# Raw five-engine kernel for a layer-normed Mamba block gated by a top-2 mixture of experts, software-pipelined over four 512-token chunks

A Trainium2 kernel in raw Bass, reviewed for correctness before it was run.

## The reference

~~~python
import numpy as np
import jax
import jax.numpy as jnp
def _softmax(x, axis=-1):
    return jax.nn.softmax(x, axis=axis)
def _gelu(x):
    return jax.nn.gelu(x, approximate=True)
def _silu(x):
    return jax.nn.silu(x)
def _sigmoid(x):
    return jax.nn.sigmoid(x)
def _layernorm(x, axis=-1, eps=1e-05):
    m = jnp.mean(x, axis=axis, keepdims=True)
    v = jnp.var(x, axis=axis, keepdims=True)
    return (x - m) / jnp.sqrt(v + eps)
def _scatter_add(tgt, idx, src, axis=0):
    return tgt.at[idx].add(src)
def _segment_sum(src, seg, n):
    return jax.ops.segment_sum(src, seg, n)
kernel_name = 'mk_recurrent_d1_jaxref_r8_d6ab42'
def setup_inputs(seed: int=0):
    np.random.seed(seed)
    _w = jnp.asarray
    def _L0_attn_setup():
        import jax, jax.numpy as jnp
        import numpy as np
        B, L, D, DIN, S, R, K = (2, 128, 128, 256, 16, 64, 4)
        key = jax.random.key(seed)
        ks = jax.random.split(key, 8)
        f = lambda k, sh, sc: jax.random.normal(k, sh, jnp.float32) * sc
        return {'x': f(ks[0], (B, L, D), 1.0), 'norm_w': jnp.ones((D,), jnp.float32), 'W_in': f(ks[1], (D, 2 * DIN), D ** (-0.5)), 'conv_w': f(ks[2], (DIN, 1, K), 0.5), 'conv_b': jnp.zeros((DIN,), jnp.float32), 'W_x': f(ks[3], (DIN, R + 2 * S), DIN ** (-0.5)), 'W_dt': f(ks[4], (R, DIN), R ** (-0.5)), 'b_dt': f(ks[5], (DIN,), 0.1), 'A_log': jnp.log(jnp.broadcast_to(jnp.arange(1, S + 1, dtype=jnp.float32), (DIN, S))), 'D_skip': jnp.ones((DIN,), jnp.float32), 'W_out': f(ks[6], (DIN, D), DIN ** (-0.5))}
    _L0_attn_in = _L0_attn_setup()
    def _L0_ffn_setup():
        import jax, jax.numpy as jnp
        import numpy as np
        E = 8
        D = 128
        H = 256
        TOP_K = 2
        key = jax.random.key(seed)
        k_x, k_g, k_w1, k_w2 = jax.random.split(key, 4)
        B, S = (4, 256)
        inp = {'input': jax.random.normal(k_x, (B, S, D), dtype=jnp.float32), 'Wg': jax.random.normal(k_g, (D, E), dtype=jnp.float32) * 0.02, 'W1': jax.random.normal(k_w1, (E, D, H), dtype=jnp.float32) * 0.02, 'b1': jnp.zeros((E, H), dtype=jnp.float32), 'W2': jax.random.normal(k_w2, (E, H, D), dtype=jnp.float32) * 0.02, 'b2': jnp.zeros((E, D), dtype=jnp.float32)}
        return inp
    _L0_ffn_in = _L0_ffn_setup()
    _d = {'L0_attn_x': _L0_attn_in['x'], 'L0_attn_norm_w': _L0_attn_in['norm_w'], 'L0_attn_W_in': _L0_attn_in['W_in'], 'L0_attn_conv_w': _L0_attn_in['conv_w'], 'L0_attn_conv_b': _L0_attn_in['conv_b'], 'L0_attn_W_x': _L0_attn_in['W_x'], 'L0_attn_W_dt': _L0_attn_in['W_dt'], 'L0_attn_b_dt': _L0_attn_in['b_dt'], 'L0_attn_A_log': _L0_attn_in['A_log'], 'L0_attn_D_skip': _L0_attn_in['D_skip'], 'L0_attn_W_out': _L0_attn_in['W_out'], 'L0_ffn_Wg': _L0_ffn_in['Wg'], 'L0_ffn_W1': _L0_ffn_in['W1'], 'L0_ffn_b1': _L0_ffn_in['b1'], 'L0_ffn_W2': _L0_ffn_in['W2'], 'L0_ffn_b2': _L0_ffn_in['b2']}
    _x0 = _d['L0_attn_x']
    _d['L0_attn_x'] = jax.random.normal(jax.random.fold_in(jax.random.key(seed), 1), (8, 256, 128), dtype=_x0.dtype)
    del _x0
    return _d
def reference(L0_attn_x, L0_attn_norm_w, L0_attn_W_in, L0_attn_conv_w, L0_attn_conv_b, L0_attn_W_x, L0_attn_W_dt, L0_attn_b_dt, L0_attn_A_log, L0_attn_D_skip, L0_attn_W_out, L0_ffn_Wg, L0_ffn_W1, L0_ffn_b1, L0_ffn_W2, L0_ffn_b2):
    def _L0_attn_ref(x, norm_w, W_in, conv_w, conv_b, W_x, W_dt, b_dt, A_log, D_skip, W_out):
        import jax, jax.numpy as jnp
        import numpy as np
        B, L, D, DIN, S, R, K = (2, 128, 128, 256, 16, 64, 4)
        eps = 1e-05
        xn = x * jax.lax.rsqrt(jnp.mean(x * x, axis=-1, keepdims=True) + eps) * norm_w
        xz = xn @ W_in
        xi, z = jnp.split(xz, 2, axis=-1)
        xt = jnp.transpose(xi, (0, 2, 1))
        xc = jax.lax.conv_general_dilated(xt, conv_w, (1,), [(K - 1, 0)], feature_group_count=DIN)
        xc = jnp.transpose(xc, (0, 2, 1)) + conv_b
        xc = jax.nn.silu(xc)
        xd = xc @ W_x
        dt, Bm, Cm = jnp.split(xd, [R, R + S], axis=-1)
        dt = jax.nn.softplus(dt @ W_dt + b_dt)
        A = -jnp.exp(A_log)
        dA = jnp.exp(dt[..., None] * A)
        dBu = (dt * xc)[..., None] * Bm[:, :, None, :]
        def comb(c1, c2):
            a1, b1 = c1
            a2, b2 = c2
            return (a1 * a2, a2 * b1 + b2)
        _, h = jax.lax.associative_scan(comb, (dA, dBu), axis=1)
        y = jnp.einsum('blds,bls->bld', h, Cm) + D_skip * xc
        y = y * jax.nn.silu(z)
        return x + y @ W_out
    def _L0_ffn_ref(input, Wg, W1, b1, W2, b2):
        import jax, jax.numpy as jnp
        import numpy as np
        E = 8
        D = 128
        H = 256
        TOP_K = 2
        logits = jnp.einsum('bsd,de->bse', input, Wg)
        probs = jax.nn.softmax(logits, axis=-1)
        top_vals, top_idx = jax.lax.top_k(probs, TOP_K)
        top_vals = top_vals / jnp.sum(top_vals, axis=-1, keepdims=True)
        onehot = jax.nn.one_hot(top_idx, E, dtype=input.dtype)
        mask = jnp.sum(onehot, axis=2)
        scores = jnp.sum(onehot * top_vals[..., None], axis=2)
        xm = input[None] * jnp.moveaxis(mask, -1, 0)[..., None]
        h = jnp.einsum('ebsd,edh->ebsh', xm, W1) + b1[:, None, None, :]
        h = jax.nn.relu(h)
        y = jnp.einsum('ebsh,ehd->ebsd', h, W2) + b2[:, None, None, :]
        out = jnp.sum(y * jnp.moveaxis(scores, -1, 0)[..., None], axis=0)
        return out
    x = L0_attn_x
    xn = _layernorm(x, axis=-1)
    s = _L0_attn_ref(xn, L0_attn_norm_w, L0_attn_W_in, L0_attn_conv_w, L0_attn_conv_b, L0_attn_W_x, L0_attn_W_dt, L0_attn_b_dt, L0_attn_A_log, L0_attn_D_skip, L0_attn_W_out)
    g = _silu(_L0_ffn_ref(xn, L0_ffn_Wg, L0_ffn_W1, L0_ffn_b1, L0_ffn_W2, L0_ffn_b2))
    x = x + s * g
    return x
_drawn_inputs = setup_inputs
def setup_inputs(seed=0):
    import zlib
    import numpy as np
    out = dict(_drawn_inputs(seed))
    spreads = {'L0_attn_norm_w': (1.0, 0.6),
     'L0_attn_conv_b': (0.0, 0.8),
     'L0_attn_D_skip': (1.0, 0.6),
     'L0_ffn_b1': (0.0, 0.77),
     'L0_ffn_b2': (0.0, 0.1)}
    factors = {'L0_attn_W_dt': 4.717, 'L0_attn_b_dt': 8.0, 'L0_attn_A_log': 8.0}
    for name, (base, spread) in spreads.items():
        noise = np.random.default_rng([zlib.crc32(name.encode()), seed]).standard_normal(out[name].shape)
        drawn = base * np.exp(spread * noise) if base else spread * noise
        out[name] = jnp.asarray(drawn.astype(out[name].dtype))
    for name, factor in factors.items():
        out[name] = (out[name] * factor).astype(out[name].dtype)
    return out
~~~

## The kernel

A first version; none has passed the check yet.

The kernel computes the selective-scan block and the expert mixture on the same normalised input and combines them as x + s·silu(moe). Each chunk holds two sequences and is scanned in 32 units of 8 channels × 16 states. dt and dt·x are split exactly into three bf16 pieces, restacked by DMA, and spread over partitions with a 0/1 matmul. While one chunk is scanned, projections and gating for the next chunk and the experts of the current one run as jobs through three rotating PSUM banks, all ordered by hand-counted semaphores.

~~~python
from contextlib import ExitStack
import concourse.bass as bass
from concourse import mybir
ALU = mybir.AluOpType
ACT = mybir.ActivationFunctionType
AX = mybir.AxisListType
F32 = mybir.dt.float32
BF16 = mybir.dt.bfloat16
U32 = mybir.dt.uint32
P = 128
BATCH, SEQ, D = 8, 256, 128
DIN, STATES, RANK, TAPS = 256, 16, 64, 4
EXPERTS, HID = 8, 256
EPS = 1e-5
TOK = BATCH * SEQ
CH = 512
BPC = CH // SEQ
TPC = CH // P
CHUNKS = TOK // CH
DB = DIN // P
GD = P // STATES
GL = 32 // GD
NQ = P // 32
UNITS = DB * GL * NQ
PACK = NQ
HB = HID // P
PAD = TAPS - 1
FAR = 3.0e38
V_A, V_B1, V_BDT, V_CB, V_DS, V_NW, V_END = 0, 32, 48, 50, 52, 54, 55
PRE_JOBS = ["tn", "tr", "z0", "z1", "gl", "xc0", "xc1", "dt", "B", "C", "gs", "gb", "v0", "v1", "nop"]
EMPTIED_BY_DVE = {"gl", "o"} | {f"y{e}" for e in range(EXPERTS)}
SLOTS = {
    0: ["m0a"], 1: ["m0b"], 2: ["tn"], 3: ["tr", "y0"],
    4: ["m1a"], 5: ["z0", "z1"], 6: ["m1b", "gl"], 7: ["xc0"], 8: ["xc1"],
    9: ["y1"], 10: ["m2a", "m2b"], 11: ["dt"], 12: ["B", "gs"], 13: ["C", "gb"], 14: ["v0", "v1"],
    15: ["y2"], 16: ["m3a"], 17: ["m3b"], 18: ["y3"], 19: ["m4a"], 20: ["m4b"], 21: ["y4"],
    22: ["m5a"], 23: ["m5b"], 24: ["y5"], 25: ["m6a"], 26: ["m6b"], 27: ["y6"],
    28: ["m7a"], 29: ["m7b"], 30: ["y7"], 31: ["nop", "nop2", "nop3"],
}
PERIOD_JOBS = [j for n in range(UNITS) for j in SLOTS[n]] + ["o"]
GATE_STEPS = 14
AUX = 3
REDUCE_AT = {4 * m + 5: m for m in range(UNITS // PACK - 1)}
def emptied(jobs, name=None):
    upto = jobs if name is None else jobs[:jobs.index(name) + 1]
    v = sum(j in EMPTIED_BY_DVE for j in upto)
    return len(upto) - v, v
def mamba_moe(nc, x, norm_w, W_in, conv_w, conv_b, W_x, W_dt, b_dt, A_log, D_skip, W_out,
              Wg, W1, b1, W2, b2, out):
    last_jobs = [j for j in PERIOD_JOBS if j not in PRE_JOBS and j[:3] != "nop"]
    assert len(PRE_JOBS) % AUX == 0 and len(PERIOD_JOBS) % AUX == 0, (len(PRE_JOBS), len(PERIOD_JOBS))
    with ExitStack() as ctx:
        def sb(name, shape, dt=F32):
            return ctx.enter_context(nc.sbuf_tensor(name, shape, dt))
        def sem(name):
            return ctx.enter_context(nc.semaphore(name))
        x_sb = sb("x_sb", [P, CHUNKS, TPC, D])
        xn = sb("xn", [P, CHUNKS, TPC, D])
        acc = sb("acc", [P, CHUNKS, CH])
        s_sb = xn[:, :, :, :].rearrange("p c t d -> p c (t d)")
        xr = sb("xr", [P, TPC, D])
        sq = sb("sq", [P, D])
        xnT_next = sb("xnT_next", [P, CH])
        xnT = sb("xnT", [P, CH])
        xrT = sb("xrT", [P, BPC, PAD + SEQ])
        zr = sb("zr", [P, DB, CH])
        xv = sb("xv", [P, DB, CH])
        sz = sb("sz", [P, 2, DB, CH])
        xc = sb("xc", [P, 2, DB, CH])
        Bt = sb("Bt", [P, 2, CH])
        Ct = sb("Ct", [P, 2, CH])
        dtp = sb("dtp", [P, CH])
        ev = sb("ev", [P, DB, CH])
        rl = sb("rl", [P, DB, CH])
        lg1p, corr = zr, xv
        parts = sb("parts", [P, DB, 2, 3, CH])
        stack = sb("stack", [P, DB, NQ, 2, CH])
        win = sb("win", [P, 2 * DIN])
        wtap = sb("wtap", [P, TAPS, DIN])
        cwb = parts[:, 0, 0, 0:2, :].rearrange("p a b -> p (a b)").rearrange("p (d k) -> p d k", k=TAPS)
        wx = sb("wx", [P, DB, RANK + 2 * STATES])
        wB = sb("wB", [P, DB, GD, STATES])
        wC = sb("wC", [P, DB, GD, STATES])
        wR = sb("wR", [P, DB, P])
        wdt = sb("wdt", [P, DIN])
        wout = sb("wout", [P, DB, D])
        wg = sb("wg", [P, EXPERTS])
        w1 = sb("w1", [P, EXPERTS, HID])
        w2 = sb("w2", [P, EXPERTS, HB, D])
        b2d = sb("b2d", [TPC * EXPERTS, TPC, D])
        rows = sb("rows", [V_END, P])
        cols = sb("cols", [P, V_END])
        negA = sb("negA", [P, 32])
        ident = sb("ident", [P, P])
        own = sb("own", [P, GD])
        sel = sb("sel", [96, GL, GD, STATES], BF16)
        rsel = sb("rsel", [P, GL, 32])
        iota8 = sb("iota8", [P, TPC, EXPERTS])
        mhalf = sb("mhalf", [P, TPC])
        st = sb("st", [P, TPC, 6])
        mv = sb("mv", [P, TPC, 2])
        ve = sb("ve", [P, TPC])
        rstd = sb("rstd", [P, TPC])
        ms = sb("ms", [P, TPC])
        me = sb("me", [P, TPC])
        rr = sb("rr", [P, TPC])
        gmx = sb("gmx", [P, TPC])
        glc = sb("glc", [P, TPC, EXPERTS])
        gex = sb("gex", [P, TPC, EXPERTS])
        gsm = sb("gsm", [P, TPC])
        gri = sb("gri", [P, TPC])
        gp = sb("gp", [P, TPC, EXPERTS])
        gv8 = sb("gv8", [P, TPC, 8])
        gi8 = sb("gi8", [P, TPC, 8], U32)
        gif = sb("gif", [P, TPC, 2])
        gs2 = sb("gs2", [P, TPC])
        grs = sb("grs", [P, TPC])
        gvn = sb("gvn", [P, TPC, 2])
        goh = sb("goh", [P, 2, TPC, EXPERTS])
        gw = sb("gw", [P, 2, TPC, EXPERTS])
        score = sb("score", [P, 2, TPC, EXPERTS])
        sT = sb("sT", [TPC * EXPERTS, P])
        dbu = sb("dbu", [P, 2, CH])
        hs = sb("hs", [P, 3, CH])
        hc = sb("hc", [P, 2 * PACK, CH])
        hT = sb("hT", [P, 2, HB, CH])
        yg = sb("yg", [P, DB, CH])
        def bank(name):
            return ctx.enter_context(nc.psum_tensor(name, [P, CH], F32))
        pd = [bank(f"pd{i}") for i in range(2)]
        pu = [bank(f"pu{i}") for i in range(2)]
        py = bank("py")
        px = [bank(f"px{i}") for i in range(AUX)]
        x_first, x_rest = sem("x_first"), sem("x_rest")
        w_in, w_moe = sem("w_in"), sem("w_moe")
        consts = sem("consts")
        setup = sem("setup")
        vec_t, vec_c, expA = sem("vec_t"), sem("vec_c"), sem("expA")
        ln_mv, ln_ve, ln_rstd, ln_xn = sem("ln_mv"), sem("ln_ve"), sem("ln_rstd"), sem("ln_xn")
        ln_st = sem("ln_st")
        rms_ms, rms_me, rms_r, rms_xr = sem("rms_ms"), sem("rms_me"), sem("rms_r"), sem("rms_xr")
        silu_done = sem("silu_done")
        e_done, l_done = sem("e_done"), sem("l_done")
        round_done, corr_done, lsum_done, dt_done = sem("round_done"), sem("corr_done"), sem("lsum_done"), sem("dt_done")
        u_done, far_done, r1_done, parts_done = sem("u_done"), sem("far_done"), sem("r1_done"), sem("parts_done")
        stacked = [sem("stacked0"), sem("stacked1")]
        gate_exp, gate_step, score_done = sem("gate_exp"), sem("gate_step"), sem("score_done")
        xnT_copied = sem("xnT_copied")
        filled = sem("filled")
        act_emptied, dve_emptied = sem("act_emptied"), sem("dve_emptied")
        dt_spread, u_spread = sem("dt_spread"), sem("u_spread")
        decay_done, dbu_done, scan_done, hc_done = sem("decay_done"), sem("dbu_done"), sem("scan_done"), sem("hc_done")
        reduced = sem("reduced")
        y_taken, yg_done = sem("y_taken"), sem("yg_done")
        moe_acc = sem("moe_acc")
        g_done, sg_done, o_done, stored = sem("g_done"), sem("sg_done"), sem("o_done"), sem("stored")
        xv_dram = x.rearrange("b (h p) d -> p (b h) d", p=P)
        ov_dram = out.rearrange("b (h p) d -> p (b h) d", p=P)
        N_WIN, N_WMOE = 12, 3
        PA, PV = emptied(PRE_JOBS)
        QA, QV = emptied(PERIOD_JOBS)
        NPRE, NPER = len(PRE_JOBS), len(PERIOD_JOBS)
        def base(c):
            return (0, 0, 0) if c < 0 else (NPRE + c * NPER, PA + c * QA, PV + c * QV)
        def jobs_of(c):
            return PRE_JOBS if c < 0 else (PERIOD_JOBS if c < CHUNKS - 1 else last_jobs)
        def bank_of(c, job):
            return px[jobs_of(c).index(job) % AUX]
        def wait_filled(eng, c, job):
            eng.wait_ge(filled, base(c)[0] + jobs_of(c).index(job) + 1)
        def wait_emptied(eng, c, job):
            a, v = emptied(jobs_of(c), job)
            if job in EMPTIED_BY_DVE:
                eng.wait_ge(dve_emptied, base(c)[2] + v)
            else:
                eng.wait_ge(act_emptied, base(c)[1] + a)
        block = ctx.enter_context(nc.Block())
        @block.sync
        def _(sp):
            sp.dma_start(x_sb[:, 0], xv_dram[:, 0:TPC, :]).then_inc(x_first, 16)
            sp.dma_start(win[:, :], W_in[:, :]).then_inc(w_in, 16)
            sp.dma_start(rows[V_A:V_A + 32, :], A_log.rearrange("(g d) s -> g (d s)", d=GD)).then_inc(w_in, 16)
            sp.dma_start(rows[V_B1:V_B1 + 16, :], b1.rearrange("e (b p) -> (e b) p", p=P)).then_inc(w_in, 16)
            sp.dma_start(rows[V_BDT:V_BDT + 2, :], b_dt.rearrange("(b p) -> b p", p=P)).then_inc(w_in, 16)
            sp.dma_start(rows[V_CB:V_CB + 2, :], conv_b.rearrange("(b p) -> b p", p=P)).then_inc(w_in, 16)
            sp.dma_start(rows[V_DS:V_DS + 2, :], D_skip.rearrange("(b p) -> b p", p=P)).then_inc(w_in, 16)
            sp.dma_start(rows[V_NW:V_NW + 1, :], norm_w.rearrange("(b p) -> b p", p=P)).then_inc(w_in, 16)
            sp.dma_start(parts[:, 0, 0, 0:2, :].rearrange("p a b -> p (a b)"),
                         conv_w.rearrange("d a k -> a (d k)").to_broadcast([P, DIN * TAPS])).then_inc(w_in, 16)
            sp.dma_start(wx[:, :, :], W_x.rearrange("(b p) n -> p b n", p=P)).then_inc(w_in, 16)
            sp.dma_start(wdt[0:RANK, :], W_dt[:, :]).then_inc(w_in, 16)
            sp.dma_start(wout[:, :, :], W_out.rearrange("(b p) n -> p b n", p=P)).then_inc(w_in, 16)
            sp.dma_start(wg[:, :], Wg[:, :]).then_inc(w_in, 16)
            sp.dma_start(x_sb[:, 1:CHUNKS], xv_dram[:, TPC:CHUNKS * TPC, :].rearrange("p (c t) d -> p c t d", t=TPC)).then_inc(x_rest, 16)
            sp.dma_start(w1[:, :, :], W1.rearrange("e d h -> d e h")).then_inc(w_moe, 16)
            sp.dma_start(w2[:, :, :, :], W2.rearrange("e (b p) d -> p e b d", p=P)).then_inc(w_moe, 16)
            sp.wait_ge(consts, 2)
            for i in range(TPC):
                sp.dma_start(b2d[i * EXPERTS:(i + 1) * EXPERTS, i, :], b2[:, :]).then_inc(w_moe, 16)
            def restack(k):
                sp.wait_ge(parts_done, k + 1)
                for b in range(DB):
                    if k > 0:
                        sp.wait_ge(u_spread, UNITS * (k - 1) + (b + 1) * UNITS // DB)
                    for p in range(3):
                        for q in range(NQ):
                            sp.dma_start(stack[32 * p:32 * p + 32, b, q, :, :],
                                         parts[32 * q:32 * q + 32, b, :, p, :]).then_inc(stacked[b], 16)
            for k in range(CHUNKS):
                restack(k)
            for k in range(CHUNKS):
                sp.wait_ge(o_done, k + 1)
                sp.dma_start(ov_dram[:, k * TPC:(k + 1) * TPC, :],
                             xn[:, k]).then_inc(stored, 16)
            sp.wait_ge(stored, 16 * CHUNKS)
        @block.gpsimd
        def _(pool):
            pool.memset(ident[:, :], 0.0).then_inc(consts, 1)
            pool.memset(b2d[:, :, :], 0.0).then_inc(consts, 1)
            pool.memset(mhalf[:, :], -0.5).then_inc(consts, 1)
            pool.memset(own[:, :], 1.0).then_inc(consts, 1)
            pool.wait_ge(consts, 4)
            pool.affine_select(out=ident[:, :], in_=ident[:, :], compare_op=ALU.not_equal, fill=1.0,
                               base=0, pattern=[[-1, P]], channel_multiplier=1).then_inc(consts, 1)
            pool.affine_select(out=own[:, :], in_=own[:, :], compare_op=ALU.is_ge, fill=0.0,
                               base=0, pattern=[[-STATES, GD]], channel_multiplier=1).then_inc(consts, 1)
            pool.wait_ge(consts, 6)
            pool.affine_select(out=own[:, :], in_=own[:, :], compare_op=ALU.is_ge, fill=0.0,
                               base=STATES - 1, pattern=[[STATES, GD]], channel_multiplier=-1).then_inc(consts, 1)
            for e in range(EXPERTS):
                pool.memset(iota8[:, :, e:e + 1], float(e)).then_inc(consts, 1)
            def inverse_root(k, have, n, src, scale, mid, mid_sem, dst, dst_sem):
                pool.wait_ge(have, n)
                pool.tensor_scalar(mid[:, :], src, scale, EPS, ALU.mult, ALU.add).then_inc(mid_sem, 1)
                pool.wait_ge(mid_sem, k + 1)
                pool.tensor_tensor(dst[:, :], mid[:, :], mhalf[:, :], ALU.pow).then_inc(dst_sem, 1)
            def ln_root(k):
                inverse_root(k, ln_mv, k + 1, mv[:, :, 1], 1.0, ve, ln_ve, rstd, ln_rstd)
            def rms_root(k):
                inverse_root(k, rms_ms, k + 1, ms[:, :], 1.0 / D, me, rms_me, rr, rms_r)
            def softplus_sum(k):
                pool.wait_ge(l_done, k + 1)
                pool.wait_ge(corr_done, k + 1)
                pool.tensor_tensor(lg1p[:, :, :], lg1p[:, :, :], corr[:, :, :], ALU.subtract).then_inc(lsum_done, 1)
                pool.wait_ge(lsum_done, k + 1)
                if k > 0:
                    for b in range(DB):
                        pool.wait_ge(stacked[b], 16 * 3 * NQ * k)
                pool.tensor_tensor(parts[:, :, 0, 0, :], lg1p[:, :, :], rl[:, :, :], ALU.add).then_inc(dt_done, 1)
            def times_C(c, n):
                u = UNITS * c + n
                pool.wait_ge(scan_done, u + 1)
                if u >= 2 * PACK:
                    pool.wait_ge(reduced, u // PACK - 1)
                pool.tensor_tensor(hc[:, n % (2 * PACK), :], hs[:, u % 3, :], Ct[:, c % 2, :], ALU.mult)\
                    .then_inc(hc_done, 1)
            def finish(c):
                pool.wait_ge(g_done, c + 1)
                wait_emptied(pool, c, "o")
                pool.tensor_tensor(s_sb[:, c, :], s_sb[:, c, :], acc[:, c, :], ALU.mult).then_inc(sg_done, 1)
                pool.wait_ge(sg_done, c + 1)
                pool.tensor_tensor(s_sb[:, c, :], s_sb[:, c, :],
                                   x_sb[:, c].rearrange("p t d -> p (t d)"), ALU.add).then_inc(o_done, 1)
            ln_root(0)
            rms_root(0)
            softplus_sum(0)
            for c in range(CHUNKS):
                for n in range(UNITS):
                    times_C(c, n)
                    if c < CHUNKS - 1:
                        if n == 0:
                            ln_root(c + 1)
                        if n == 1:
                            rms_root(c + 1)
                        if n == 17:
                            softplus_sum(c + 1)
                    elif n in (12, 16, 20):
                        finish((n - 12) // 4)
            finish(CHUNKS - 1)
        @block.scalar
        def _(act):
            act.preload_act_table_set("natural_log_exp_and_others")
            act.wait_ge(vec_t, 1)
            act.activation(cols[:, :], px[0][:, 0:V_END], ACT.Copy).then_inc(vec_c, 1)
            act.wait_ge(vec_c, 1)
            act.activation(negA[:, :], cols[:, V_A:V_A + 32], ACT.Exp).then_inc(expA, 1)
            def squares(k):
                act.wait_ge(ln_xn, k + 1)
                if k > 0:
                    act.wait_ge(rms_me, k)
                for i in range(TPC):
                    last = act.activation(sq[:, :], xn[:, k, i, :], ACT.Square, accum_out=ms[:, i:i + 1])
                last.then_inc(rms_ms, 1)
            def decay(c, n):
                u = UNITS * c + n
                b, gl, q = n // (GL * NQ), n // NQ % GL, n % NQ
                g = (b * NQ + q) * GL + gl
                act.wait_ge(dt_spread, u + 1)
                act.activation(pd[n % 2][:, :], pd[n % 2][:, :], ACT.Exp, scale=negA[:, g:g + 1]).then_inc(decay_done, 1)
            def silu(k):
                act.preload_act_table_set("silu_and_others")
                wait_emptied(act, k - 1, "xc1")
                if k >= 2:
                    act.wait_ge(yg_done, DB * (k - 1))
                act.activation(xc[:, k % 2], xv[:, :, :], ACT.Silu).then_inc(silu_done, 1)
                act.activation(sz[:, k % 2], zr[:, :, :], ACT.Silu).then_inc(silu_done, 1)
                act.preload_act_table_set("natural_log_exp_and_others")
            def log1p_exp(k):
                wait_emptied(act, k - 1, "v1")
                act.activation(ev[:, :, :], ev[:, :, :], ACT.Exp, scale=-1.0).then_inc(e_done, 1)
                act.wait_ge(e_done, k + 1)
                act.activation(lg1p[:, :, :], ev[:, :, :], ACT.Ln, bias=1.0).then_inc(l_done, 1)
            def empty(c, job):
                if job in EMPTIED_BY_DVE:
                    return
                k = c + 1
                src = bank_of(c, job)
                wait_filled(act, c, job)
                if job == "tn":
                    if c >= 0:
                        wait_emptied(act, c - 1, "gl")
                        act.wait_ge(xnT_copied, c + 1)
                    ins = act.activation(xnT_next[:, :], src[:, :], ACT.Copy)
                elif job == "tr":
                    ins = act.activation(xrT[:, :, PAD:PAD + SEQ], src[:, :].rearrange("p (b t) -> p b t", b=BPC),
                                         ACT.Copy, scale=cols[:, V_NW:V_NW + 1])
                elif job in ("z0", "z1"):
                    if k > 0:
                        act.wait_ge(dt_done, k)
                    ins = act.activation(zr[:, int(job[1]), :], src[:, :], ACT.Copy)
                elif job in ("xc0", "xc1"):
                    b = int(job[2])
                    if k > 0:
                        act.wait_ge(lsum_done, k)
                    ins = act.activation(xv[:, b, :], src[:, :], ACT.Identity, bias=cols[:, V_CB + b:V_CB + b + 1])
                elif job == "dt":
                    ins = act.activation(dtp[:, :], src[:, :], ACT.Copy)
                elif job == "B":
                    if k >= 2:
                        act.wait_ge(dbu_done, UNITS * (k - 1))
                    ins = act.activation(Bt[:, k % 2, :], src[:, :], ACT.Copy)
                elif job == "C":
                    if k >= 2:
                        act.wait_ge(hc_done, UNITS * (k - 1))
                    ins = act.activation(Ct[:, k % 2, :], src[:, :], ACT.Copy)
                elif job in ("v0", "v1"):
                    b = int(job[1])
                    if k > 0:
                        act.wait_ge(corr_done, k)
                        act.wait_ge(dt_done, k)
                    act.activation(rl[:, b, :], src[:, :], ACT.Relu, bias=cols[:, V_BDT + b:V_BDT + b + 1])
                    ins = act.activation(ev[:, b, :], src[:, :], ACT.Abs, bias=cols[:, V_BDT + b:V_BDT + b + 1])
                elif job == "gs":
                    ins = act.activation(sT[:, :], src[0:TPC * EXPERTS, 0:P], ACT.Copy)
                elif job == "gb":
                    ins = act.activation(acc[:, k, :], src[:, :], ACT.Copy)
                elif job[0] == "m":
                    e, b = int(job[1]), "ab".index(job[2])
                    if e >= 2:
                        act.wait_ge(filled, base(c)[0] + jobs_of(c).index(f"y{e - 2}") + 1)
                    elif c > 0:
                        act.wait_ge(filled, base(c - 1)[0] + jobs_of(c - 1).index(f"y{e + 6}") + 1)
                    ins = act.activation(hT[:, e % 2, b, :], src[:, :], ACT.Relu,
                                         bias=cols[:, V_B1 + HB * e + b:V_B1 + HB * e + b + 1])
                else:
                    ins = act.activation(sq[:, 0:1], src[:, 0:1], ACT.Copy)
                ins.then_inc(act_emptied, 1)
            def gate_e(k):
                act.wait_ge(gate_step, GATE_STEPS * k + 2)
                act.activation(gex[:, :, :], glc[:, :, :], ACT.Exp).then_inc(gate_exp, 1)
            def copy_xnT(c):
                wait_emptied(act, c - 1, "tn")
                if c > 0:
                    wait_emptied(act, c - 1, "m7b")
                act.activation(xnT[:, :], xnT_next[:, :], ACT.Copy).then_inc(xnT_copied, 1)
            squares(0)
            for job in PRE_JOBS:
                if job == "dt":
                    silu(0)
                if job == "gs":
                    gate_e(0)
                empty(-1, job)
            log1p_exp(0)
            copy_xnT(0)
            decay(0, 0)
            for c in range(CHUNKS):
                more = c < CHUNKS - 1
                if c > 0:
                    copy_xnT(c)
                for n in range(UNITS):
                    if n + 1 < UNITS:
                        decay(c, n + 1)
                    elif more:
                        decay(c + 1, 0)
                    if more and n == 1:
                        squares(c + 1)
                    if more and n == 10:
                        silu(c + 1)
                    if more and n == 9:
                        gate_e(c + 1)
                    for job in SLOTS[n]:
                        if job in jobs_of(c):
                            empty(c, job)
                    if more and n == 15:
                        log1p_exp(c + 1)
                    if not more and n == 10:
                        act.preload_act_table_set("silu_and_others")
                        for k in range(CHUNKS - 1):
                            act.wait_ge(moe_acc, EXPERTS * TPC * (k + 1))
                            act.activation(acc[:, k, :], acc[:, k, :], ACT.Silu).then_inc(g_done, 1)
                        act.preload_act_table_set("natural_log_exp_and_others")
            act.preload_act_table_set("silu_and_others")
            act.wait_ge(moe_acc, EXPERTS * TPC * CHUNKS)
            act.activation(acc[:, CHUNKS - 1, :], acc[:, CHUNKS - 1, :], ACT.Silu).then_inc(g_done, 1)
        @block.vector
        def _(dve):
            dve.memset(xrT[:, :, 0:PAD], 0.0).then_inc(setup, 1)
            dve.memset(wR[:, :, :], 0.0).then_inc(setup, 1)
            dve.memset(wdt[RANK:P, :], 0.0).then_inc(setup, 1)
            dve.memset(rsel[:, :, :], 0.0).then_inc(setup, 1)
            def stats(k):
                dve.wait_ge(x_first if k == 0 else x_rest, 16)
                for i in range(TPC):
                    last = dve.bn_stats(st[:, i, :], x_sb[:, k, i, :])
                last.then_inc(ln_st, 1)
                dve.wait_ge(ln_st, k + 1)
                if k > 0:
                    dve.wait_ge(ln_ve, k)
                for i in range(TPC):
                    last = dve.bn_aggr(mv[:, i, :], st[:, i, :])
                last.then_inc(ln_mv, 1)
            def normalise(k):
                dve.wait_ge(ln_mv, k + 1)
                dve.wait_ge(ln_rstd, k + 1)
                for i in range(TPC):
                    last = dve.tensor_scalar(xn[:, k, i, :], x_sb[:, k, i, :], mv[:, i, 0:1], rstd[:, i:i + 1],
                                             ALU.subtract, ALU.mult)
                last.then_inc(ln_xn, 1)
            def scale_rows(k):
                dve.wait_ge(ln_xn, k + 1)
                dve.wait_ge(rms_r, k + 1)
                if k > 0:
                    wait_emptied(dve, k - 2, "tr")
                for i in range(TPC):
                    last = dve.tensor_scalar(xr[:, i, :], xn[:, k, i, :], rr[:, i:i + 1], None, ALU.mult)
                last.then_inc(rms_xr, 1)
            stats(0)
            normalise(0)
            dve.wait_ge(w_in, 16 * N_WIN)
            for t in range(TAPS):
                dve.tensor_tensor(wtap[:, t, :], win[:, 0:DIN], cwb[:, :, t], ALU.mult).then_inc(setup, 1)
            scale_rows(0)
            dve.wait_ge(setup, 8)
            for b in range(DB):
                for w, o in ((wB, RANK), (wC, RANK + STATES)):
                    dve.tensor_copy(w[:, b], wx[:, b, None, o:o + STATES].to_broadcast([P, GD, STATES])).then_inc(setup, 1)
                dve.tensor_copy(wR[:, b, 0:RANK], wx[:, b, 0:RANK]).then_inc(setup, 1)
            dve.wait_ge(consts, 7)
            for p in range(3):
                s = slice(32 * p, 32 * p + 32)
                dve.tensor_copy(sel[s, :, :, :].rearrange("p g d s -> p (g d) s"),
                                ident[s, s, None].to_broadcast([32, 32, STATES])).then_inc(setup, 1)
            for g in range(GL):
                dve.tensor_copy(rsel[:, g, g * GD:(g + 1) * GD], own[:, :]).then_inc(setup, 1)
            dve.wait_ge(expA, 1)
            dve.tensor_scalar(negA[:, :], negA[:, :], -1.0, None, ALU.mult).then_inc(setup, 1)
            def gate(k):
                n = [GATE_STEPS * k]
                def link(ins):
                    n[0] += 1
                    ins.then_inc(gate_step, 1)
                    dve.wait_ge(gate_step, n[0])
                src = bank_of(k - 1, "gl")[:, 0:TPC * EXPERTS].rearrange("p (t e) -> p t e", e=EXPERTS)
                wide = [P, TPC, EXPERTS]
                wait_filled(dve, k - 1, "gl")
                link(dve.tensor_reduce(gmx[:, :], src, AX.X, ALU.max))
                dve.tensor_tensor(glc[:, :, :], src, gmx[:, :, None].to_broadcast(wide), ALU.subtract).then_inc(gate_step, 1)
                n[0] += 1
                dve.wait_ge(gate_step, n[0])
                dve.tensor_copy(gs2[:, 0:1], src[:, 0, 0:1]).then_inc(dve_emptied, 1)
                yield
                dve.wait_ge(gate_exp, k + 1)
                link(dve.tensor_reduce(gsm[:, :], gex[:, :, :], AX.X, ALU.add))
                link(dve.reciprocal(gri[:, :], gsm[:, :]))
                link(dve.tensor_tensor(gp[:, :, :], gex[:, :, :], gri[:, :, None].to_broadcast(wide), ALU.mult))
                for i in range(TPC):
                    last = dve.max(gv8[:, i, :], gp[:, i, :])
                link(last)
                for i in range(TPC):
                    last = dve.max_index(gi8[:, i, :], gv8[:, i, :], gp[:, i, :])
                link(last)
                yield
                link(dve.tensor_copy(gif[:, :, :], gi8[:, :, 0:2]))
                link(dve.tensor_tensor(gs2[:, :], gv8[:, :, 0], gv8[:, :, 1], ALU.add))
                link(dve.reciprocal(grs[:, :], gs2[:, :]))
                link(dve.tensor_tensor(gvn[:, :, :], gv8[:, :, 0:2], grs[:, :, None].to_broadcast([P, TPC, 2]), ALU.mult))
                for j in range(2):
                    last = dve.tensor_tensor(goh[:, j], iota8[:, :, :], gif[:, :, j:j + 1].to_broadcast(wide), ALU.is_equal)
                link(last)
                for j in range(2):
                    last = dve.tensor_tensor(gw[:, j], goh[:, j], gvn[:, :, j:j + 1].to_broadcast(wide), ALU.mult)
                link(last)
                link(dve.tensor_tensor(score[:, k % 2], gw[:, 0], gw[:, 1], ALU.add))
                assert n[0] == GATE_STEPS * (k + 1), n[0]
                yield
            def correction(k):
                dve.wait_ge(e_done, k + 1)
                dve.tensor_scalar(corr[:, :, :], ev[:, :, :], 1.0, -1.0, ALU.add, ALU.add).then_inc(round_done, 1)
                dve.wait_ge(round_done, k + 1)
                dve.tensor_tensor(corr[:, :, :], corr[:, :, :], ev[:, :, :], ALU.subtract).then_inc(corr_done, 1)
            def upper(t):
                return t.bitcast(BF16).rearrange("p a b (t two) -> p a b t two", two=2)[:, :, :, :, 1]
            def times_dt(k):
                dve.wait_ge(dt_done, k + 1)
                dve.tensor_tensor(parts[:, :, 1, 0, :], parts[:, :, 0, 0, :], xc[:, k % 2], ALU.mult).then_inc(u_done, 1)
                dve.wait_ge(u_done, k + 1)
                dve.memset(parts[:, :, 0, 0, SEQ:CH:SEQ], FAR).then_inc(far_done, 1)
                dve.wait_ge(far_done, k + 1)
            def split(k, b, first):
                p = 0 if first else 1
                if not first:
                    dve.wait_ge(r1_done, DB * k + b + 1)
                src = parts[:, b, :, p, :]
                up = src.bitcast(BF16).rearrange("p a (t two) -> p a t two", two=2)[:, :, :, 1]
                ins = dve.tensor_tensor(parts[:, b, :, p + 1, :], src, up, ALU.subtract)
                if first:
                    ins.then_inc(r1_done, 1)
                elif b == DB - 1:
                    ins.then_inc(parts_done, 1)
            def times_B(c, n):
                u = UNITS * c + n
                dve.wait_ge(u_spread, u + 1)
                if u >= 2:
                    dve.wait_ge(scan_done, u - 1)
                dve.tensor_tensor(dbu[:, n % 2, :], pu[n % 2][:, :], Bt[:, c % 2, :], ALU.mult).then_inc(dbu_done, 1)
            def scan(c, n):
                u = UNITS * c + n
                dve.wait_ge(decay_done, u + 1)
                dve.wait_ge(dbu_done, u + 1)
                if u >= 3:
                    dve.wait_ge(hc_done, u - 2)
                dve.tensor_tensor_scan(hs[:, u % 3, :], pd[n % 2][:, :], dbu[:, n % 2, :], 0.0, ALU.mult, ALU.add)\
                    .then_inc(scan_done, 1)
            def gate_y(c, b):
                i = DB * c + b
                dve.wait_ge(reduced, UNITS // PACK * c + (b + 1) * UNITS // PACK // DB)
                if c > 0:
                    wait_emptied(dve, c - 1, "o")
                dve.scalar_tensor_tensor(yg[:, b, :], xc[:, c % 2, b, :], cols[:, V_DS + b:V_DS + b + 1], py[:, :],
                                         ALU.mult, ALU.add).then_inc(y_taken, 1)
                dve.wait_ge(y_taken, i + 1)
                dve.tensor_tensor(yg[:, b, :], yg[:, b, :], sz[:, c % 2, b, :], ALU.mult).then_inc(yg_done, 1)
            def empty(c, job):
                if job[0] == "y":
                    e = int(job[1])
                    src = bank_of(c, job)
                    wait_filled(dve, c, job)
                    if e == 0:
                        wait_emptied(dve, c - 1, "gb")
                    for i in range(TPC):
                        t = slice(i * D, (i + 1) * D)
                        n = (c * EXPERTS + e) * TPC + i
                        if e > 0:
                            dve.wait_ge(moe_acc, n - TPC + 1)
                        dve.scalar_tensor_tensor(acc[:, c, t], src[:, t], score[:, c % 2, i, e:e + 1], acc[:, c, t],
                                                 ALU.mult, ALU.add).then_inc(moe_acc, 1)
                    dve.wait_ge(moe_acc, (c * EXPERTS + e + 1) * TPC)
                    dve.tensor_copy(gs2[:, 0:1], src[:, 0:1]).then_inc(dve_emptied, 1)
                elif job == "o":
                    wait_filled(dve, c, job)
                    dve.tensor_tensor(s_sb[:, c, :], bank_of(c, job)[:, :], xn[:, c].rearrange("p t d -> p (t d)"),
                                      ALU.add).then_inc(dve_emptied, 1)
            for _ in gate(0):
                pass
            correction(0)
            times_dt(0)
            for b in range(DB):
                split(0, b, True)
            for b in range(DB):
                split(0, b, False)
            times_B(0, 0)
            for c in range(CHUNKS):
                more = c < CHUNKS - 1
                gates = gate(c + 1) if more else None
                for n in range(UNITS):
                    if n + 1 < UNITS:
                        times_B(c, n + 1)
                    elif more:
                        times_B(c + 1, 0)
                    scan(c, n)
                    if n == 18:
                        gate_y(c, 0)
                    if more:
                        if n == 0:
                            stats(c + 1)
                            normalise(c + 1)
                        if n == 1:
                            scale_rows(c + 1)
                        if n in (7, 9, 10):
                            next(gates)
                        if n == 15:
                            correction(c + 1)
                        if n == 18:
                            times_dt(c + 1)
                        if n in (19, 20):
                            split(c + 1, n - 19, True)
                        if n in (21, 22):
                            split(c + 1, n - 21, False)
                    for job in SLOTS[n]:
                        if job in jobs_of(c) and job in EMPTIED_BY_DVE:
                            empty(c, job)
                gate_y(c, 1)
                empty(c, "o")
        @block.tensor
        def _(pe):
            pe.wait_ge(w_in, 16 * N_WIN)
            pe.wait_ge(consts, 7)
            pe.transpose(px[0][:, 0:V_END], rows[:, :], ident[0:V_END, 0:V_END]).then_inc(vec_t, 1)
            def spread(c, n):
                u = UNITS * c + n
                b, gl, q = n // (GL * NQ), n // NQ % GL, n % NQ
                if n % (GL * NQ) == 0:
                    pe.wait_ge(stacked[b], 16 * 3 * NQ * (c + 1))
                w = sel[:, gl].rearrange("p d s -> p (d s)")
                for kind, dst, used, done in ((0, pd, scan_done, dt_spread), (1, pu, dbu_done, u_spread)):
                    if u >= 2:
                        pe.wait_ge(used, u - 1)
                    up = stack[0:96, b, q, kind, :].bitcast(BF16).rearrange("p (t two) -> p t two", two=2)[:, :, 1]
                    pe.matmul(dst[n % 2][:, :], w, up, start=True, stop=True).then_inc(done, 1)
            def reduce_pack(c, m):
                b, gl = m // GL, m % GL
                pe.wait_ge(hc_done, UNITS * c + PACK * (m + 1))
                if gl == 0 and DB * c + b > 0:
                    pe.wait_ge(y_taken, DB * c + b)
                for q in range(NQ):
                    last = pe.matmul(py[32 * q:32 * q + 32, :], rsel[:, gl, :], hc[:, (PACK * m + q) % (2 * PACK), :],
                                     start=gl == 0, stop=gl == GL - 1)
                last.then_inc(reduced, 1)
            def fill(c, job):
                jobs, k = jobs_of(c), c + 1
                j = jobs.index(job)
                dst = px[j % AUX]
                if j >= AUX:
                    wait_emptied(pe, c, jobs[j - AUX])
                elif c >= 0:
                    pe.wait_ge(act_emptied, base(c)[1])
                    pe.wait_ge(dve_emptied, base(c)[2])
                elif j == 0:
                    pe.wait_ge(vec_c, 1)
                if job == "tn":
                    pe.wait_ge(ln_xn, k + 1)
                    for i in range(TPC):
                        last = pe.transpose(dst[:, i * P:(i + 1) * P], xn[:, k, i, :], ident[:, :])
                elif job == "tr":
                    pe.wait_ge(rms_xr, k + 1)
                    for i in range(TPC):
                        last = pe.transpose(dst[:, i * P:(i + 1) * P], xr[:, i, :], ident[:, :])
                elif job in ("z0", "z1"):
                    wait_emptied(pe, c, "tr")
                    o = DIN + int(job[1]) * P
                    last = pe.matmul(dst[:, :], win[:, o:o + P], xrT[:, :, PAD:PAD + SEQ], start=True, stop=True)
                elif job in ("xc0", "xc1"):
                    wait_emptied(pe, c, "tr")
                    if c < 0:
                        pe.wait_ge(setup, 8)
                    b = int(job[2])
                    for t in range(TAPS):
                        last = pe.matmul(dst[:, :], wtap[:, t, b * P:(b + 1) * P], xrT[:, :, t:t + SEQ],
                                         start=t == 0, stop=t == TAPS - 1)
                elif job in ("dt", "B", "C"):
                    pe.wait_ge(silu_done, 2 * k + 1)
                    if c < 0:
                        pe.wait_ge(setup, 14)
                    for b in range(DB):
                        w = {"dt": wR[:, b, :], "B": wB[:, b].rearrange("p d s -> p (d s)"),
                             "C": wC[:, b].rearrange("p d s -> p (d s)")}[job]
                        last = pe.matmul(dst[:, :], w, xc[:, k % 2, b, :], start=b == 0, stop=b == DB - 1)
                elif job in ("v0", "v1"):
                    wait_emptied(pe, c, "dt")
                    b = int(job[1])
                    last = pe.matmul(dst[:, :], wdt[:, b * P:(b + 1) * P], dtp[:, :], start=True, stop=True)
                elif job == "gl":
                    wait_emptied(pe, c, "tn")
                    for i in range(TPC):
                        last = pe.matmul(dst[:, i * EXPERTS:(i + 1) * EXPERTS], xnT_next[:, i * P:(i + 1) * P], wg[:, :],
                                         start=True, stop=True)
                elif job == "gs":
                    pe.wait_ge(gate_step, GATE_STEPS * (k + 1))
                    last = pe.transpose(dst[0:TPC * EXPERTS, 0:P], score[:, k % 2].rearrange("p t e -> p (t e)"), ident[:, :])
                elif job == "gb":
                    wait_emptied(pe, c, "gs")
                    if c < 0:
                        pe.wait_ge(w_moe, 16 * 6)
                    last = pe.matmul(dst[:, :], sT[:, :], b2d[:, :, :].rearrange("e t d -> e (t d)"), start=True, stop=True)
                elif job[0] == "m":
                    e, b = int(job[1]), "ab".index(job[2])
                    pe.wait_ge(xnT_copied, c + 1)
                    last = pe.matmul(dst[:, :], w1[:, e, b * P:(b + 1) * P], xnT[:, :], start=True, stop=True)
                elif job[0] == "y":
                    e = int(job[1])
                    wait_emptied(pe, c, f"m{e}b")
                    for i in range(TPC):
                        for b in range(HB):
                            last = pe.matmul(dst[:, i * D:(i + 1) * D], hT[:, e % 2, b, i * P:(i + 1) * P], w2[:, e, b, :],
                                             start=b == 0, stop=b == HB - 1)
                elif job == "o":
                    pe.wait_ge(yg_done, DB * (c + 1))
                    for i in range(TPC):
                        for b in range(DB):
                            last = pe.matmul(dst[:, i * D:(i + 1) * D], yg[:, b, i * P:(i + 1) * P], wout[:, b, :],
                                             start=b == 0, stop=b == DB - 1)
                else:
                    last = pe.matmul(dst[:, 0:EXPERTS], ident[:, :], wg[:, :], start=True, stop=True)
                last.then_inc(filled, 1)
            for job in PRE_JOBS:
                fill(-1, job)
            pe.wait_ge(setup, 22)
            spread(0, 0)
            for c in range(CHUNKS):
                for n in range(UNITS):
                    if n + 1 < UNITS:
                        spread(c, n + 1)
                    elif c < CHUNKS - 1:
                        spread(c + 1, 0)
                    for job in SLOTS[n]:
                        if job in jobs_of(c):
                            fill(c, job)
                    if n in REDUCE_AT:
                        reduce_pack(c, REDUCE_AT[n])
                reduce_pack(c, UNITS // PACK - 1)
                fill(c, "o")
_INS = ["L0_attn_x", "L0_attn_norm_w", "L0_attn_W_in", "L0_attn_conv_w", "L0_attn_conv_b", "L0_attn_W_x",
        "L0_attn_W_dt", "L0_attn_b_dt", "L0_attn_A_log", "L0_attn_D_skip", "L0_attn_W_out",
        "L0_ffn_Wg", "L0_ffn_W1", "L0_ffn_b1", "L0_ffn_W2", "L0_ffn_b2"]
def kernel(**inputs):
    import numpy as np
    import concourse.bacc as bacc
    from concourse.bass_utils import run_bass_kernel_spmd
    nc = bacc.Bacc("TRN2", target_bir_lowering=False, num_devices=1)
    arrays, args = {}, []
    for name in _INS:
        a = np.ascontiguousarray(inputs[name])
        arrays[f"in_{name}"] = a
        args.append(nc.dram_tensor(f"in_{name}", a.shape, mybir.dt.from_np(a.dtype), kind="ExternalInput").ap())
    args.append(nc.dram_tensor("out_0", (BATCH, SEQ, D), F32, kind="ExternalOutput").ap())
    mamba_moe(nc, *args)
    r = run_bass_kernel_spmd(nc, [arrays], core_ids=[0])
    return r.results[0]["out_0"]
~~~

## The check

The check is the build for the chip, then a run in the instruction-level simulator with its race detector on. The run must end, and the outputs must be finite and agree with the reference within bounds. The ways it can end:

A. it passes
B. a data race: two accesses to the same memory (SBUF, PSUM or DRAM) that nothing orders, a PSUM bank conflict among them
C. a semaphore race: a wait that different increments can meet, or an increment or clear that is not ordered with a wait and can change what the wait sees
D. deadlock or hang: instructions wait on each other for ever, whether the build finds the cycle, the simulator stops, or the run times out
E. NaN or inf turns up in an output or on the way
F. wrong values: finite, but they differ from the reference by more than the check allows
G. a read of memory that was never written or still holds another tile's data, or an access out of bounds
H. the build refuses the kernel: no space, an operand or instruction that the hardware rules do not allow, or a check of the builder such as low-precision accumulation
I. the chip stops the program with an error

## The review, before the run

**Space.** The SBUF tensors sum to about 208,400 bytes per partition. The "SBUF — State Buffer" page of the Trainium skill leaves roughly 208 KiB (212,992 bytes) on trn2, so they fit with little spare. PSUM is `pd`×2, `pu`×2, `py` and `px`×3, which is exactly eight banks.

**Rotating banks.** `PRE_JOBS` has 15 entries and `PERIOD_JOBS` has 42, both multiples of 3. PE fills in list order and ScalarE empties in list order. VectorE empties y0, gl (at n=7), y1…y7, o, which is also list order. Totals are PA=14, PV=1 and QV=10, and the final `dve_emptied` is 31+9=40, as `finish(3)` expects. The first three jobs of a period wait for everything in the previous one. `last_jobs` is indexed consistently by every engine.

**Setup counts.** `w_in` gets 12 DMAs and `w_moe` gets 6. `setup` goes 4 memsets, 8 after the taps, 14 after wB/wC/wR, 17 after sel, 21 after rsel and 22 after negA. The waits at 8, 14 and 22 match. `ident` and `own` are final at `consts` 7. `iota8` is written later, but VectorE is ordered after it through `ln_rstd`.

**Scan ring.** `spread` waits for `scan_done` and `dbu_done` ≥ u−1, which frees the bank used by unit u−2. `hs` has three slots and waits for `hc_done` ≥ u−2. `hc` has eight slots and waits for `reduced` ≥ u//4−1, exactly the pack that used the slot. `py` is restarted only after `y_taken`.

**parts and stack.** Pool rewrites `parts` only after `stacked[b]` ≥ 192k, and SP rewrites `stack[b]` only after the matching `u_spread`. No round of DMA increments can therefore help satisfy an earlier round's wait. The conv weights parked in `parts` are consumed before `corr_done`.

**Aliases.** `zr`/`lg1p` is guarded by `dt_done` and `xv`/`corr` by `lsum_done`. `s_sb` replaces `xn` only after the chunk's transposes, squares and row scaling.

**Double buffers.** `xc` and `sz` wait on `yg_done`, `Bt` on `dbu_done`, `Ct` on `hc_done`, `hT` on the filled y job two experts back, and `xnT` on m7b being emptied.

**Deadlock.** Each slot was traced for its cross-engine needs. The `gs` fill at n=12 needs 14 gate steps, finished at n=10. `gate_y(c, 0)` at n=18 needs pack 3, issued at n=17. `spread(c+1,0)` at n=31 needs `parts_done` from n=22. `nop3` needs y7, emptied at n=30. No cycle appears, including in the prologue.

**Same-engine reads after writes.** The gate chain, bn_stats to bn_aggr, the correction, both split passes, gate_y and the expert accumulation each wait on their own semaphore. Only write-after-write and write-after-read rely on in-order execution (`sq`, `gs2`).

**PSUM accumulation.** The y and o groups finish one column slice before the next `start`. The four groups in `py` lie in separate quadrants, and the "PSUM — Partial Sum Buffer" page says the written-bits are cleared per bank and quadrant.

**Numerics.** Truncating to upper halves three times covers 24 significand bits, so the spread is exact. Setting dt to `FAR` at token 256, after u is formed, makes the decay zero. FAR and its pieces are finite; scaling by negA may reach −inf only inside the Exp, which returns 0. The log1p correction preserves tiny dt. The channel map 32q+8gl+d agrees among `sel`, `negA` and `rsel`. Bias b2 enters through the block-diagonal `b2d`.

**Uninitialised reads.** wR's spare columns and wdt's lower half are zeroed. `stack` rows 96–127 are never read, and all 55 `rows` are loaded.

**Least trust.** The builder-facing forms deserve it: size-changing `bitcast` on strided views, `ALU.pow` in a Pool tensor_tensor, `py[32*q:32*q+32, :]` starting at partition 96, a three-dimensional moving operand against a flat output, and positional `tensor_reduce` arguments. Next is how strictly the race detector treats unsynchronised same-engine overwrites.

A 0.57, B 0.11, C 0.03, D 0.06, E 0.03, F 0.06, G 0.03, H 0.10, I 0.01
Forecast: A.

## The result

The version failed with a data race.

~~~text
RaceCondition: Single-core race (core 0)
WRITE(sq) without proper synchronization with prior op WRITE(sq) which is Activation instruction #3, but this WRITE is only synchronized with Activation instructions through #1.
Prior Instruction I-671 : ACT Activation wait:S[ln_xn]>=1 out=[dt.float32@sq_set:[[128, 128], [1, 128]], dt.float32@ms_set:[[4, 128], [1, 1]]] in=[dt.float32@xn_set:[[2048, 128], [1, 128]], 0, 1, 0] func=ActivationFunctionType.Square 
Current Instruction I-672 : ACT Activation out=[dt.float32@sq_set:[[128, 128], [1, 128]], dt.float32@ms_set+1:[[4, 128], [1, 1]]] in=[dt.float32@xn_set+128:[[2048, 128], [1, 128]], 0, 1, 0] func=ActivationFunctionType.Square 
~~~

## The repair

A later version passed the same check. Against the failing version:

~~~diff
--- before.py
+++ after.py
@@ -25,7 +25,7 @@
 PACK = NQ
 HB = HID // P
 PAD = TAPS - 1
-FAR = 3.0e38
+FAR = 1.0e28
 V_A, V_B1, V_BDT, V_CB, V_DS, V_NW, V_END = 0, 32, 48, 50, 52, 54, 55
 PRE_JOBS = ["tn", "tr", "z0", "z1", "gl", "xc0", "xc1", "dt", "B", "C", "gs", "gb", "v0", "v1", "nop"]
 EMPTIED_BY_DVE = {"gl", "o"} | {f"y{e}" for e in range(EXPERTS)}
@@ -59,7 +59,7 @@
         acc = sb("acc", [P, CHUNKS, CH])
         s_sb = xn[:, :, :, :].rearrange("p c t d -> p c (t d)")
         xr = sb("xr", [P, TPC, D])
-        sq = sb("sq", [P, D])
+        sq = sb("sq", [P, TPC, D])
         xnT_next = sb("xnT_next", [P, CH])
         xnT = sb("xnT", [P, CH])
         xrT = sb("xrT", [P, BPC, PAD + SEQ])
@@ -99,6 +99,7 @@
         mhalf = sb("mhalf", [P, TPC])
         st = sb("st", [P, TPC, 6])
         mv = sb("mv", [P, TPC, 2])
+        nops = sb("nops", [P, len(PRE_JOBS) + CHUNKS * len(PERIOD_JOBS)])
         ve = sb("ve", [P, TPC])
         rstd = sb("rstd", [P, TPC])
         ms = sb("ms", [P, TPC])
@@ -287,9 +288,10 @@
             def squares(k):
                 act.wait_ge(ln_xn, k + 1)
                 if k > 0:
+                    act.wait_ge(rms_ms, k)
                     act.wait_ge(rms_me, k)
                 for i in range(TPC):
-                    last = act.activation(sq[:, :], xn[:, k, i, :], ACT.Square, accum_out=ms[:, i:i + 1])
+                    last = act.activation(sq[:, i, :], xn[:, k, i, :], ACT.Square, accum_out=ms[:, i:i + 1])
                 last.then_inc(rms_ms, 1)
             def decay(c, n):
                 u = UNITS * c + n
@@ -315,6 +317,7 @@
                     return
                 k = c + 1
                 src = bank_of(c, job)
+                j = base(c)[0] + jobs_of(c).index(job)
                 wait_filled(act, c, job)
                 if job == "tn":
                     if c >= 0:
@@ -363,7 +366,7 @@
                     ins = act.activation(hT[:, e % 2, b, :], src[:, :], ACT.Relu,
                                          bias=cols[:, V_B1 + HB * e + b:V_B1 + HB * e + b + 1])
                 else:
-                    ins = act.activation(sq[:, 0:1], src[:, 0:1], ACT.Copy)
+                    ins = act.activation(nops[:, j:j + 1], src[:, 0:1], ACT.Copy)
                 ins.then_inc(act_emptied, 1)
             def gate_e(k):
                 act.wait_ge(gate_step, GATE_STEPS * k + 2)
~~~

## Which parts matter

Each of these was run through the same check:

- only the part of the repair at lines 62 to 62 (from `sq = sb("sq", [P, D])`) of the failing version: was refused by the build ("AssertionError: activation free size mismatch: AP[0] has 512 elements per partition, AP[1] has 128 elements per partition /   line 746, in kernel: mamba_moe(nc, *args) /   line 280, in mamba_moe: @block.scalar")
- only the part of the repair at lines 290 to 292 (from `act.wait_ge(rms_me, k)`) of the failing version: was refused by the build ("IndexError: too many indices for AP: access pattern is 2-dimensional, but 3 were indexed /   line 747, in kernel: mamba_moe(nc, *args) /   line 280, in mamba_moe: @block.scalar")
- the repair without its part at lines 28 to 28 (from `FAR = 3.0e38`) of the failing version: produced NaN or inf ("NonfiniteError: dt.float32@pd0_set:[[512, 128], [1, 512]]_scaled_and_biased has 120 nonfinite elements, 0.18310546875%")
- the repair without its part at lines 62 to 62 (from `sq = sb("sq", [P, D])`) of the failing version: was refused by the build ("IndexError: too many indices for AP: access pattern is 2-dimensional, but 3 were indexed /   line 749, in kernel: mamba_moe(nc, *args) /   line 281, in mamba_moe: @block.scalar")
- the repair without its part at lines 290 to 292 (from `act.wait_ge(rms_me, k)`) of the failing version: was refused by the build ("AssertionError: activation free size mismatch: AP[0] has 512 elements per partition, AP[1] has 128 elements per partition /   line 748, in kernel: mamba_moe(nc, *args) /   line 281, in mamba_moe: @block.scalar")
- the repair without its part at lines 366 to 366 (from `ins = act.activation(sq[:, 0:1], src[:, 0:1], ACT.Copy)`) of the failing version: was refused by the build ("AssertionError: activation free size mismatch: AP[0] has 128 elements per partition, AP[1] has 1 elements per partition /   line 749, in kernel: mamba_moe(nc, *args) /   line 281, in mamba_moe: @block.scalar")

## Why

**The fault.** `squares(k)` issues four ScalarE activations back to back, and all four write one scratch tile:

`last = act.activation(sq[:, :], xn[:, k, i, :], ACT.Square, accum_out=ms[:, i:i + 1])`

Nothing stands between the trips. Only the fourth carries an increment, `last.then_inc(rms_ms, 1)`, and ScalarE does not wait on it inside the loop. The checker does not take program order on ScalarE as an order between two writes of the same bytes.

**The message, counted.** Leaving out the table preload, ScalarE's first activation is the `cols` copy and its second the `negA` Exp. The third is the Square of `squares(0)` with i=0. `act.wait_ge(vec_c, 1)` orders later work behind the first activation. `act.wait_ge(ln_xn, k + 1)` waits on VectorE. When the i=1 Square (I-672) writes `sq`, the engine is therefore synchronised "through #1", while the earlier write is "#3" (I-671). Their `ms` columns are distinct; `sq` is the overlap.

**What removes it.** `sq = sb("sq", [P, TPC, D])` with `sq[:, i, :]` gives each trip its own slice, so the four writes no longer overlap. These two lines need each other. Every run with one and not the other was refused by the build over shape or rank.

**The nop jobs.** They also wrote `sq[:, 0:1]`. In a period they are jobs 38, 39 and 40. The fill of `nop2` waits only for job 36, `m7b`, so nothing orders the write of `nop2` after that of `nop`. By the code this is a second overlap of the same kind. The `nops` tile gives each its own column: 15 + 4·42 = 183. The run without the line at 366 failed only on shape, so no run shows this race reported.

**The added wait.** `act.wait_ge(rms_ms, k)` orders chunk k's writes behind the previous call's squares. The existing wait on `rms_me` already implies it through Pool, which waits for `rms_ms` before it raises `rms_me`. No run separates the new wait, so whether the checker needs it is open.

**Cure or silence.** The overlap within a call is truly gone. No line reads `sq`, however, so the values computed do not change.

**FAR is a separate fault.** The repair without it fails with 120 nonfinite elements in the scaled input of the Exp on `pd0`. `A_log` is 8·ln(s), so |negA| runs from 1 to 16⁸ ≈ 4.3e9. 3.0e38 times 2⁸ already overflows fp32, and only state 1 stays finite. That is 15 states × 8 channels = 120 elements at token 256 of one unit, and 120/65,536 is the printed 0.18310546875%. With 1.0e28 the largest product is about 4.3e37, which is finite, and exp(−1e28) is still 0. The page "ScalarE: Activation LUTs" gives exp(−Inf) = 0, so the mathematics held; the checker refuses the intermediate. This has nothing to do with the race.

**Not settled.** No run applied the `sq` lines alone as a pair, nor kept the nops on `sq` in a form that builds.

## On a chip

The race should do no harm on a chip: `sq` is a dump for the main output of Square and of the nop copies, no instruction reads it, and the sums that matter go to separate columns of `ms`. This rests on the code alone; no chip run is shown.

## The review in hindsight

The review found the place and let it go: "Only write-after-write and write-after-read rely on in-order execution (`sq`, `gs2`)." It assumed that the checker accepts in-order issue for overwrites, then listed that very question under least trust and gave B only 0.11. Writing out the four trips of `squares` would have shown four full-tile writes to `sq[:, :]` with no increment before the last and no ScalarE wait between them. The same check on jobs 38 to 40 shows the nops unordered as well.

Bracketing `sq` with `gs2` hid the difference. In the expert jobs VectorE waits on its own `moe_acc` before each `gs2` copy, and that count comes from work issued after the previous such copy. The passing version left `gs2` alone.

A second miss was waiting behind the first: "scaling by negA may reach −inf only inside the Exp, which returns 0." The overflow was seen, but the check also covers nonfinite values on the way, as the run without the `FAR` line shows.

## What to carry to other kernels

In a raw kernel, list every tile that ScalarE, VectorE or GpSimd writes more than once, scratch and dump outputs included, and find the semaphore wait or explicit drain on that engine that covers the earlier write; the race detector refused two ScalarE writes of one tile that were in program order. A tile nobody reads still counts. Separate slices remove the overlap between the writes that use them, but on those engines a slice written again later still needs such a wait or drain. When a large sentinel is later scaled inside an activation, multiply it by the largest scale the inputs allow, because a nonfinite intermediate there fails the check even where the final function would return 0.
